# A change to a kernel

A Trainium2 kernel in raw Bass. Each change is traced through the code before it is run; then its result is given, and at the end why.

## The inputs

From the reference program:

~~~python
kernel_name = 'mk_macaron_d2_jaxref_r8_e0b0c8'
~~~

The reference program's inputs, by name, type and shape:

~~~text
L0_attn_x: float32 [4, 512, 128]
L0_attn_wq: float32 [128, 128]
L0_attn_wk: float32 [128, 128]
L0_attn_wv: float32 [128, 128]
L0_attn_out_w: float32 [128, 128]
L0_attn_out_b: float32 [128]
L0_ffn_q_node_w: float32 [15, 128]
L0_ffn_q_node_b: float32 [15]
L0_ffn_q_w1: float32 [16, 128, 64]
L0_ffn_q_b1: float32 [16, 64]
L0_ffn_q_w2: float32 [16, 64, 128]
L0_ffn_q_b2: float32 [16, 128]
L0_ffn_k_node_w: float32 [15, 128]
L0_ffn_k_node_b: float32 [15]
L0_ffn_k_w1: float32 [16, 128, 64]
L0_ffn_k_b1: float32 [16, 64]
L0_ffn_k_w2: float32 [16, 64, 128]
L0_ffn_k_b2: float32 [16, 128]
L0_ffn_v_node_w: float32 [15, 128]
L0_ffn_v_node_b: float32 [15]
L0_ffn_v_w1: float32 [16, 128, 64]
L0_ffn_v_b1: float32 [16, 64]
L0_ffn_v_w2: float32 [16, 64, 128]
L0_ffn_v_b2: float32 [16, 128]
L1_attn_norm_w: float32 [128]
L1_attn_W_in: float32 [128, 512]
L1_attn_conv_w: float32 [256, 4]
L1_attn_conv_b: float32 [256]
L1_attn_W_x: float32 [256, 96]
L1_attn_W_dt: float32 [64, 256]
L1_attn_b_dt: float32 [256]
L1_attn_A_log: float32 [256, 16]
L1_attn_D: float32 [256]
L1_attn_W_out: float32 [256, 128]
L1_ffn_gate_w: float32 [8, 128]
L1_ffn_gate_bias: float32 [8]
L1_ffn_w1: float32 [8, 256, 128]
L1_ffn_w2: float32 [8, 128, 256]
L1_ffn_w3: float32 [8, 256, 128]
L1_ffn_sw1: float32 [256, 128]
L1_ffn_sw2: float32 [128, 256]
L1_ffn_sw3: float32 [256, 128]
~~~

## The kernel

This version passes the check below. Parts that the changes do not touch are left out, as marked.

~~~python
from contextlib import ExitStack
import numpy as np
import concourse.bass as bass
from concourse import mybir
F32 = mybir.dt.float32
F32R = mybir.dt.float32r
BF16 = mybir.dt.bfloat16
ALU = mybir.AluOpType
ACT = mybir.ActivationFunctionType
AX_X = mybir.AxisListType.X
P = 128
T = 512
NT = T // P
# ... lines 14 to 18 left out
EXPERTS, MLPS = 8, 9
MSTEPS = MLPS * 2
HEADS, DH, SLOTS = 16, 8, 6
# ... lines 22 to 24 left out
HALF_ROOT = float(np.sqrt(np.float32(0.5)))
HEAD_SCALE = float(1.0 / np.sqrt(np.float32(DH)))
# ... lines 27 to 32 stand in the diff
QUADS = HEADS // 4
SLOTS_4 = [(0, 0, 4)] + [(qt, h, n) for qt, n in ((1, 2), (2, 1), (3, 1)) for h in range(0, 4, n)]
NS1 = len(SLOTS_4)
# ... lines 36 to 55 stand in the diff
POOL_STAGES = {0: "guess", 3: "rms", 8: "exp 0", 9: "exp 1", 10: "exp 2", 11: "exp 3"}
ACT_STAGES = {5: "high", 8: "exp 0"}
PE_STAGES = {4: "turn", 7: "first", 9: "second", 11: "third", 13: "fourth", 18: "weights"}
HEAD_DVE_STAGES = {0: "stats", 2: "rows", 6: "low", 7: "first", 9: "second", 10: "third", 11: "fourth", 12: "k first",
                   14: "k second", 15: "k rest", 16: "k last"}
# ... lines 61 to 64 left out
SPLITS = ["aw"] + list(range(MLPS)) + ["win"]
SPLIT_AT = {(0, i): n for n, i in enumerate(range(8, 24, 2))}
SPLIT_AT.update({(1, i): 8 + n for n, i in enumerate((10, 12, 14))})
SMALL_AT = 8
MOE_LAG = 2
ATTEND_AT = {0: [("values", 0)], 1: [("score", 2), ("turn", 1)], 3: [("turn", 2), ("score", 3)],
             5: [("weigh", 0), ("weigh", 1), ("weigh", 2), ("turn", 3)], 7: [("weigh", 3)]}
EXPS = [f"exp {t}" for t in range(NT)]
# ... lines 73 to 79 stand in the diff
        for own, ahead in ((DVE_STAGES, HEAD_DVE_STAGES), (ACT_STAGES, HEAD_ACT_STAGES), (PE_STAGES, HEAD_PE_STAGES)):
            if table is own:
                return ahead.get(i)
    if kind == "mamba":
        kept = late + ("stats", "rows", "rms", "guess")
        table = {n + 2 * (name in late): name for n, name in table.items() if name in kept}
    return table.get(i)
MAX_ROW = SLOTS * DH
class Signal:
    def __init__(self, sem, kind, per, step=1):
        self.sem, self.kind, self.per, self.step = sem, kind, per, step
        self.made = 0
    def by(self, instruction):
# ... lines 93 to 99 stand in the diff
def program(nc, A, out):
    with ExitStack() as ctx:
        def sb(name, shape, dt=F32, stack=ctx):
            return stack.enter_context(nc.sbuf_tensor(name, shape, dt))
        def sem(name):
            return ctx.enter_context(nc.semaphore(name))
        bank = ctx.enter_context(nc.psum_tensor("bank", [P, 8, T], F32))
# ... lines 107 to 110 left out
        aw = [sb(f"aw_{s}", [P, 5, P], F32R) for s in "hl"]
# ... lines 112 to 118 left out
        owT = sb("owT", [P, P])
# ... lines 120 to 133 left out
        ident = sb("ident", [P, P])
# ... lines 135 to 138 left out
        X = sb("X", [P, BATCHES, NT, P])
        xn = sb("xn", [P, 2, NT, P])
        xT = [sb(f"xT_{s}", [P, 2, T], F32R) for s in "hl"]
# ... lines 142 to 189 left out
        m_t = sb("m_t", [P, 2, T], F32, s)
        m_h = sb("m_h", [P, 3, T], F32, s)
# ... lines 192 to 211 stand in the diff
        n_xp = sb("n_xp", [P, NHALF, T + 4], F32, s)
        n_xc = sb("n_xc", [P, NHALF, T], F32, s)
# ... lines 214 to 228 left out
        stack_dram = nc.dram_tensor("stack_dram", [2, 2, P // 2, HEADS // 2, T], BF16, kind="Internal").ap()
        max_dram = nc.dram_tensor("max_dram", [QUADS, 12, T], BF16, kind="Internal").ap()
        signals = []
        def sig(name, kind, per, step=1):
            signals.append(Signal(sem(name), kind, per, step))
            return signals[-1]
# ... lines 235 to 239 left out
        rows_in = sem("rows_in")
# ... lines 241 to 247 left out
        g_var = sig("g_var", "unit", 1)
        g_rsq = sig("g_rsq", "unit", 1)
# ... lines 250 to 254 left out
        g_xl = sig("g_xl", "unit", 1)
# ... lines 256 to 287 left out
        w_lo = sig("w_lo", "once", len(SPLITS))
# ... lines 289 to 295 left out
        m_y = sig("m_y", "moe", 1)
        m_ytr = sig("m_ytr", "moe", 1)
        m_res = sig("m_res", "moe", 1)
        a_proj = sig("a_proj", "mha", 4)
        a_took = sig("a_took", "mha", 4)
        a_vpr = sig("a_vpr", "mha", 1)
# ... lines 302 to 309 stand in the diff
        a_rld = sig("a_rld", "pair", 1, 16)
        a_s1 = sig("a_s1", "mha", QUADS * NS1)
        a_m1 = sig("a_m1", "mha", QUADS * NS1)
        a_mpt = sig("a_mpt", "mha", QUADS)
        a_mtr = sig("a_mtr", "mha", QUADS)
        a_mok = sig("a_mok", "mha", QUADS)
        a_mwr = sig("a_mwr", "mha", QUADS, 16)
        a_mld = [sig(f"a_mld_{n}", "mha", 2, 16) for n in range(QUADS)]
        a_s2 = sig("a_s2", "mha", NS2)
        a_e2 = sig("a_e2", "mha", NS2)
        a_pv = sig("a_pv", "mha", 4 * NT)
        a_osb = sig("a_osb", "mha", 4)
        a_otr = sig("a_otr", "mha", 4)
        a_norm = sig("a_norm", "mha", 4)
        a_ctr = sig("a_ctr", "mha", 1)
        a_cok = sig("a_cok", "mha", 1)
        a_out = sig("a_out", "mha", 1)
# ... lines 327 to 354 left out
        n_y = sig("n_y", "mamba", 2)
        n_o = sig("n_o", "mamba", 1)
# ... lines 357 to 363 stand in the diff
            if runs_on(u):
                return
            eng.drain().then_inc(unit_done, 1)
            if u < NU - 1:
# ... lines 368 to 375 left out
        def job_bank(i):
            return (4, 5, 2, 3)[i % 4] if i < RING_OF_4 else 4 + i % 2
        def flat(ap):
            return ap.rearrange("p a b -> p (a b)")
# ... lines 380 to 382 left out
        def _(sp):
            def load(dst, src, signal):
                return sp.dma_start(dst, src).then_inc(signal, 16)
            def batch(b):
                load(X[:, b], A["x"][b].rearrange("t p d -> p t d"), x_in[b])
# ... lines 388 to 393 stand in the diff
            load(stage_rw, A["rw"], early_in)
            tree_weights(0, 0)
            load(stage_b[:], A["bias"], bias_in)
            load(block_of[:], A["block_of"], bias_in)
            tree_weights(0, 1)
            batch(1)
# ... lines 400 to 410 left out
            for side, name in enumerate(("q_rows", "k_rows")):
                for odd in range(2):
                    load(stack_dram[side, odd, MAX_ROW:], A[name][:, odd], rows_in)
            for n, what in enumerate(SPLITS):
                if n >= 2:
                    sp.wait_ge(w_lo.sem, w_lo.at(0, n - 2))
                src = A[what] if isinstance(what, str) else A["mw"][:, what * MW1:(what + 1) * MW1]
                w_in[n % 2].by(sp.dma_start(split_src(n), src))
# ... lines 419 to 457 stand in the diff
                            sp.wait_ge(m_res.sem, m_res.at(k - 1 + n, 0))
                            b = batch_of(u - 1 + n)
                            load(out[b].rearrange("t p d -> p t d"), X[:, b], x_out)
            sp.wait_ge(x_out, 16 * BATCHES)
        @block.gpsimd
        def _(pool):
# ... lines 464 to 475 left out
            def prologue(u, stage):
                if u == NU:
                    return
                kind, p = UNITS[u]
                k = kth[u]
                if stage == "guess":
                    pool.wait_ge(g_var.sem, g_var.at(u, 0))
                    g_rsq.by(nc.gpsimd.tensor_tensor(y0, ve, half[:, :, 0], ALU.pow))
                if stage == "rms" and kind == "mamba":
                    pool.wait_ge(r_var.sem, r_var.at(k, 0))
                    r_rsq.by(nc.gpsimd.tensor_tensor(y0, ve, half[:, :, 0], ALU.pow))
                if stage in EXPS and kind == "moe" and UNITS[u - 1][0] == "moe":
                    t = EXPS.index(stage)
                    pool.wait_ge(e_sub.sem, e_sub.at(k, 0))
                    e_exp.by(nc.gpsimd.tensor_tensor(gexp[:, t], euler[:, t], glog[:, t], ALU.pow))
# ... lines 491 to 496 stand in the diff
            for t in range(TREES):
                expand(t)
            pool.wait_ge(early_in, 16 * NEARLY)
            for c in range(4):
                tap(c)
            for u, (kind, p) in enumerate(UNITS):
# ... lines 503 to 520 stand in the diff
                    n_bcm.by(nc.gpsimd.tensor_copy(n_bc[32:64], n_mid[64:96]))
                    pool.wait_ge(n_bcm.sem, n_bcm.at(k, 0))
# ... lines 523 to 534 left out
        def _(act):
            def bias_part(first, src):
                b_hi.by(act.activation(parts_b[first:P], src[first:P], ACT.Copy))
            def tree_split(t, which):
                act.wait_ge(fw_in[2 * t + which], 16)
# ... lines 540 to 552 left out
            def prologue(u, stage):
                if u == NU:
                    return
                kind, p = UNITS[u]
                k = kth[u]
                if stage == "high":
                    act.wait_ge(g_tr.sem, g_tr.at(u, 0))
                    g_xh.by(act.activation(xT[0][:, p, :], bank[:, 7, :], ACT.Copy,
                                           scale=norm_w if kind == "mamba" else 1.0))
                if stage == "exp 0" and kind == "moe" and UNITS[u - 1][0] != "moe":
                    act.wait_ge(e_sub.sem, e_sub.at(k, 0))
                    for t in range(NT):
                        e_exp.by(act.activation(gexp[:, t], glog[:, t], ACT.Exp))
                if stage in HEAD_PARTS and kind == "mha":
                    side, c = divmod(HEAD_PARTS.index(stage), 3)
                    if c == 0:
                        act.wait_ge(a_rotd.sem, a_rotd.at(k, side))
                    else:
                        act.wait_ge(a_res.sem, a_res.at(k, 2 * side + c - 1))
                    if side == 1 and c == 0:
                        act.wait_ge(a_wr.sem, a_wr.at(k, 5))
                    a_prt.by(act.activation(a_parts[:, c, :], a_rot(p)[0], ACT.Copy))
            def ffn(u, k):
# ... lines 576 to 615 left out
            def probs(k, qt):
                act.wait_ge(f_max.sem, f_max.at(k, qt))
                if qt >= 2:
                    act.wait_ge(f_ptr.sem, f_ptr.at(k, qt - 2))
                f_prob.by(act.activation(f_p[:, qt % 2, :], bank[:, 5, :], ACT.Exp, bias=f_s[:, 1, qt:qt + 1],
                                         scale=LEAF_SCALE, accum_out=f_s[:, 2, qt:qt + 1]))
            def copy_pT(k, qt):
                act.wait_ge(f_ptr.sem, f_ptr.at(k, qt))
                f_pok.by(act.activation(f_pT[:, :, qt * P:(qt + 1) * P],
                                        bank[:, 6, :].rearrange("p (t q) -> p t q", t=NT), ACT.Copy))
            def moe(u, k):
                p = UNITS[u][1]
                for i in range(MSTEPS + 1):
                    if i < MSTEPS:
# ... lines 630 to 632 left out
                        elif p == 1:
                            act.wait_ge(m_hs.sem, m_hs.at(k, i - 2))
                        m_silu.by(act.activation(m_sl[:, i % 2, :], bank[:, i % 2, :], ACT.Silu))
                    hand_over(u, i - MOE_LAG * p)
# ... lines 637 to 672 stand in the diff
                    act.wait_ge(n_in.sem, n_in.at(k, m))
                    n_xps.by(act.activation(n_xp[:, m, 3:3 + T], bank[:, m, :], ACT.Copy))
# ... lines 675 to 709 left out
            def hand_over(u, i):
                if u + 1 < NU:
                    prologue(u + 1, stage_at(ACT_STAGES, i, UNITS[u + 1][0]))
# ... lines 713 to 721 left out
        def _(dve):
# ... lines 723 to 726 left out
            def tree_split(t, which):
                dve.wait_ge(fw_hi.sem, fw_hi.at(0, 2 * t + which))
# ... lines 729 to 744 left out
            def step(ins):
                steps[0] += 1
                ins.then_inc(dve_step, 1)
# ... lines 748 to 753 left out
            def stats(src):
                for t in range(NT):
                    ins = V.bn_stats(st[:, t, :], src[:, t, :])
                step(ins)
                for t in range(NT):
                    ins = V.bn_aggr(mv[:, t, :], st[:, t, :])
                step(ins)
            def prologue(u, stage):
# ... lines 762 to 771 left out
                if stage == "rows":
                    dve.wait_ge(g_var.sem, g_var.at(u, 0))
                    dve.wait_ge(g_rsq.sem, g_rsq.at(u, 0))
# ... lines 775 to 833 left out
            def ranks(cmp):
                full = [P, NT, EXPERTS, EXPERTS]
                other = gbi.unsqueeze(2).to_broadcast(full)
# ... lines 837 to 849 left out
            def add_rows(b, src, scale=1.0):
                return V.scalar_tensor_tensor(flat(X[:, b]), src, scale, flat(X[:, b]), ALU.mult, ALU.add)
            def ffn(u, k, p):
# ... lines 853 to 890 left out
            def weighted(k, b):
# ... lines 892 to 895 left out
                for qt in range(NT):
                    ins = V.scalar_tensor_tensor(X[:, b, qt, :], bank[:, 4, qt * P:(qt + 1) * P], f_s[:, 4, qt:qt + 1],
                                                 X[:, b, qt, :], ALU.mult, ALU.add)
                step(ins)
            def score_max(k, qt):
                dve.wait_ge(f_sco.sem, f_sco.at(k, qt))
                step(V.tensor_reduce(f_s[:, 0, qt:qt + 1], bank[:, 5, :], AX_X, ALU.max))
                f_max.by(V.tensor_scalar(f_s[:, 1, qt:qt + 1], f_s[:, 0, qt:qt + 1], -LEAF_SCALE, None, ALU.mult))
            def moe(u, k, p):
# ... lines 905 to 922 left out
            def mixed(k, b):
                dve.wait_ge(m_ytr.sem, m_ytr.at(k, 0))
                m_res.by(add_rows(b, bank[:, 7, :], 0.5))
                dve.wait_ge(m_res.sem, m_res.at(k, 0))
# ... lines 927 to 953 stand in the diff
                                          ALU.mult))
            def rotate(k, p, side, c):
                dve.wait_ge(a_rld.sem, a_rld.at(k // 2, 0))
                dve.wait_ge(a_proj.sem, a_proj.at(k, 2 * side + c))
                if side == 1:
                    dve.wait_ge(a_prt.sem, a_prt.at(k, 2))
                full, other = a_rot(p)
                a_took.by(V.scalar_tensor_tensor((full, other)[c], bank[:, 7, :], HEAD_SCALE if side == 0 else 1.0,
                                                 rope[:, c, :], ALU.mult, ALU.mult))
                if c == 1:
                    dve.wait_ge(a_took.sem, a_took.at(k, 2 * side + 1))
                    a_rotd.by(V.tensor_tensor(full, full, other, ALU.add))
# ... lines 966 to 979 stand in the diff
            def max_parts(k, quad):
                dve.wait_ge(a_m1.sem, a_m1.at(k, quad * NS1 + NS1 - 1))
                step(V.tensor_copy(a_mp[:, quad, :, 0, :], a_mx[:, quad]))
                step(V.tensor_tensor(a_mr[:], a_mx[:, quad], a_mp[:, quad, :, 0, :], ALU.subtract))
                step(V.tensor_copy(a_mp[:, quad, :, 1, :], a_mr[:]))
                step(V.tensor_tensor(a_mx[:, quad], a_mr[:], a_mp[:, quad, :, 1, :], ALU.subtract))
                a_mpt.by(V.tensor_copy(a_mp[:, quad, :, 2, :], a_mx[:, quad]))
            def mamba(u, k, p):
# ... lines 988 to 993 left out
                for c in range(1, 4):
                    ins = V.scalar_tensor_tensor(n_cv[:, 0, :], n_xp[:, 0, c:c + T], conv_w[:, 0, c:c + 1],
# ... lines 996 to 1045 left out
            def hand_over(u, i):
                if u + 1 < NU:
                    prologue(u + 1, stage_at(DVE_STAGES, i, UNITS[u + 1][0]))
# ... lines 1049 to 1055 left out
        def _(pe):
            mm = nc.tensor.matmul
            pe.wait_ge(early_in, 16 * NEARLY)
            def product(dst, w, x, start=True, stop=True):
                mm(dst, w[0], x[0], start=start, stop=False)
                mm(dst, w[0], x[1], start=False, stop=False)
                return mm(dst, w[1], x[0], start=False, stop=stop)
            def xs(p):
                return [xT[0][:, p, :], xT[1][:, p, :]]
            def rows(dst, src, idn):
                for t in range(NT):
                    ins = nc.tensor.transpose(dst(t), src(t), idn)
                return ins
            def back(b, src):
                return rows(lambda t: bank[:, b, t * P:(t + 1) * P], lambda t: src[:, t * P:(t + 1) * P], ident[:])
            def prologue(u, stage):
                if u == NU:
                    return
                kind, p = UNITS[u]
                k = kth[u]
                if stage == "turn":
                    pe.wait_ge(g_xn.sem, g_xn.at(u, 0))
                    src = xm[p] if kind == "mamba" else xn[:, p]
                    g_tr.by(rows(lambda t: bank[:, 7, t * P:(t + 1) * P], lambda t: src[:, t, :], ident[:]))
                if kind == "ffn":
                    if stage == "first":
                        pe.wait_ge(g_xl.sem, g_xl.at(u, 0))
                        t_sc.by(product(bank[0:96, 7, :], [rw[0][:, 0:96], rw[1][:, 0:96]], xs(p)))
                    if stage == "second":
                        pe.wait_ge(t_bit.sem, t_bit.at(k, 0))
                        t_cnt.by(mm(bank[:, 7, :], tree[:, 0, :], dbit[:], start=True, stop=True))
                    if stage in ("third", "fourth"):
                        t = ("third", "fourth").index(stage) + 1
                        pe.wait_ge(t_sel.sem, t_sel.at(k, t - 1))
                        t_cnt.by(mm(bank[:, 7, :], tree[:, t, :], dbit[:], start=True, stop=True))
                if kind == "mha" and stage in HEAD_ROTATIONS:
                    n = HEAD_ROTATIONS.index(stage)
                    if n == 0:
                        pe.wait_ge(w_lo.sem, w_lo.at(0, SPLITS.index("aw")))
                        pe.wait_ge(g_xl.sem, g_xl.at(u, 0))
                    else:
                        pe.wait_ge(a_took.sem, a_took.at(k, n - 1))
                    a_proj.by(product(bank[:, 7, :], [aw[c][:, n, :] for c in range(2)], xs(p)))
                if kind == "moe":
                    if stage == "first":
                        pe.wait_ge(g_xl.sem, g_xl.at(u, 0))
                        for t in range(NT):
                            x = [xT[c][:, p, t * P:(t + 1) * P] for c in range(2)]
                            ins = product(bank[:, 7, t * EXPERTS:(t + 1) * EXPERTS], x,
                                          [rw[0][:, 96:104], rw[1][:, 96:104]])
                        e_log.by(ins)
                    if stage == "weights":
                        pe.wait_ge(e_prt.sem, e_prt.at(k, 0))
                        tr = bank[0:96, 7, 0:T // 2].bitcast(BF16)
                        e_tr.by(rows(lambda t: tr[:, t * P:(t + 1) * P], lambda t: cparts[:, t, :], identb))
            def ready(u):
                kind, p = UNITS[u]
                pe.wait_ge(g_xl.sem, g_xl.at(u, 0))
# ... lines 1114 to 1161 left out
            def score(k, qt):
                if qt == 0:
                    pe.wait_ge(f_evl.sem, f_evl.at(k, 1))
                else:
                    pe.wait_ge(f_prob.sem, f_prob.at(k, qt - 1))
                f_sco.by(product(bank[:, 5, :], [f_q[c][:, qt * P:(qt + 1) * P] for c in range(2)],
                                 [f_k[c][:] for c in range(2)]))
            def turn(k, qt):
                pe.wait_ge(f_prob.sem, f_prob.at(k, qt))
                if qt:
                    pe.wait_ge(f_pok.sem, f_pok.at(k, qt - 1))
                f_ptr.by(rows(lambda t: bank[:, 6, t * P:(t + 1) * P],
                              lambda t: f_p[:, qt % 2, t * P:(t + 1) * P], ident[:]))
            def weigh(k, qt):
                pe.wait_ge(f_pok.sem, f_pok.at(k, qt))
                pe.wait_ge(f_vok.sem, f_vok.at(k, 0))
                for kt in range(NT):
                    ins = mm(bank[:, 4, qt * P:(qt + 1) * P], f_pT[:, kt, qt * P:(qt + 1) * P], f_v[:, kt, :],
                             start=kt == 0, stop=kt == NT - 1)
                f_pv.by(ins)
            def moe(u, k, p):
                x = xs(p)
                ready(u)
                if k == 0:
                    pe.wait_ge(w_lo.sem, w_lo.at(0, len(SPLITS) - 1))
                for i in range(MSTEPS + 2):
# ... lines 1188 to 1210 left out
                    hand_over(u, i - MOE_LAG * p)
# ... lines 1212 to 1215 left out
            def rows_of_y(k):
# ... lines 1217 to 1274 stand in the diff
            def bank_free(k, i):
# ... lines 1276 to 1296 stand in the diff
                if job == "turn":
                    pe.wait_ge(a_mpt.sem, a_mpt.at(k, n))
                    tr = bank[0:12, b, 0:T // 2].bitcast(BF16)
                    a_mtr.by(rows(lambda t: tr[:, t * P:(t + 1) * P], lambda t: flat(a_mp[:, n, t]), identb))
# ... lines 1301 to 1306 stand in the diff
                for n in range(4):
                    n_in.by(product(bank[:, n, :], [win[c][:, n, :] for c in range(2)], x))
                pe.wait_ge(n_xps.sem, n_xps.at(k, 1))
                pe.wait_ge(n_fill.sem, n_fill.at(k, 0))
                for c in range(4):
                    ins = mm(bank[:, 5, :], taps[:, c, :], n_xp[:, 1, c:c + T], start=c == 0, stop=c == 3)
                n_cvp.by(ins)
                for m in range(2):
                    pe.wait_ge(n_sil.sem, n_sil.at(k, 2 + m))
                    ins = mm(bank[0:96, 4, :], wx[:, m, :], n_xc[:, m, :], start=m == 0, stop=m == 1)
# ... lines 1317 to 1341 left out
                for t in range(NT):
                    for m in range(2):
                        ins = mm(bank[:, 6, t * P:(t + 1) * P], n_db[:, m, t * P:(t + 1) * P], wout[:, m, :],
                                 start=m == 0, stop=m == 1)
                n_o.by(ins)
            def hand_over(u, i):
                if u + 1 < NU:
                    prologue(u + 1, stage_at(PE_STAGES, i, UNITS[u + 1][0]))
# ... lines 1350 to 1354 left out
        for signal in signals:
            signal.whole()
def constants():
# ... lines 1358 to 1362 left out
    rope = np.stack([np.concatenate([cos, cos]), np.concatenate([-sin, sin])], 1)
# ... lines 1364 to 1394 left out
        for _ in range(3):
# ... lines 1396 to 1402 left out
    for n, part in enumerate(parts(slopes)):
# ... lines 1404 to 1406 left out
    for n, part in enumerate(parts(-slopes[:, None] * pos[None, :])):
# ... lines 1408 to 1454 left out
    for at, name in ((13, "conv_b"), (15, "b_dt"), (17, "D")):
        col[:, at:at + 2] = a[f"L1_attn_{name}"].reshape(NHALF, P).T
    d["gate_b"] = np.broadcast_to(a["L1_ffn_gate_bias"], (P, EXPERTS))
    d.update(fw1=fw1.reshape(P, -1), fw2=fw2.reshape(P, -1), bias=bias, rw=rw, col=col, mw=mw.reshape(P, -1), mw2=mw2)
# ... lines 1459 to 1475 left out
~~~

## The check

Each version is built for the chip and then run in the instruction-level simulator with its race detector on. The run must end, and the outputs must be finite and agree with the reference within bounds. A version can fail by a data race, a semaphore race, a deadlock, NaN or inf, wrong values, a read of memory that it has not written, or a refusal by the build. The simulator fills memory that was never written with NaN and refuses most reads of bytes that still belong to an earlier tile.

## Change 1, to the kernel above

~~~diff
--- before.py
+++ after.py
@@ -27,6 +27,7 @@
 LAYERS = ["ffn", "mha", "ffn", "moe", "mamba", "moe"]
 UNITS = [(kind, slot) for _ in range(PAIRS) for kind in LAYERS for slot in range(2)]
 PER_PAIR = 2 * len(LAYERS)
+UNITS_OF_HEADS = [u for u, (kind, _) in enumerate(UNITS) if kind == "mha"]
 COUNT = {kind: sum(1 for u in UNITS if u[0] == kind) for kind in LAYERS}
 COUNT["unit"], COUNT["pair"], COUNT["once"] = len(UNITS), PAIRS, 1
 PART_RUNS = [(0, 3, 0), (3, 2, 1), (5, 1, 2)]
@@ -36,20 +37,39 @@
 STEPS_4 = 2 * NT
 NS2 = QUADS * STEPS_4
 def heads_plan():
-    early, rate = NS1 + 11, 1.5
-    jobs = [("slot", n) for n in range(QUADS * NS1)]
-    for quad in range(QUADS):
-        jobs.insert((quad + 1) * NS1 + quad + 2, ("turn", quad))
-    plan = {-1: jobs[:early]}
-    for step in range(NS2):
-        at = [int(early + rate * (step + n)) for n in range(2)]
-        plan[step] = jobs[at[0]:at[1]]
+    def maxima(x):
+        jobs = [("slot", x, n) for n in range(QUADS * NS1)]
+        for quad in range(QUADS):
+            jobs.insert((quad + 1) * NS1 + quad + 2, ("turn", x, quad))
+        return jobs
+    plan = {step: [] for step in range(-1, 2 * NS2 + 1)}
+    first, second = maxima(0), maxima(1)
+    plan[-1] = [("vals", 0, 0)] + first[:NS1 + 11]
+    first = first[NS1 + 11:]
+    for step in range(2 * NS2):
+        count = int(1.5 * (step + 1)) - int(1.5 * step)
+        plan[step] += first[:count]
+        first = first[count:]
+        if step == NEXT_VALUES:
+            plan[step].append(("vals", 1, 0))
+        for start, stop, count in NEXT_MAXIMA:
+            if start <= step < stop:
+                plan[step] += second[:count]
+                second = second[count:]
+        x, quad = divmod(step // STEPS_4 - 1, QUADS)
         if step % STEPS_4 == 5 and step > STEPS_4:
-            plan[step].append(("rows", step // STEPS_4 - 1))
-    plan[NS2] = [("rows", QUADS - 1)]
+            plan[step].append(("rows", x, quad))
+        if step == NS2 + 7:
+            plan[step].append(("ctr", 0, 0))
+        if step == NS2 + 9:
+            plan[step].append(("out", 0, 0))
+    plan[2 * NS2] = [("rows", 1, QUADS - 1), ("ctr", 1, 0), ("out", 1, 0)]
+    assert not first and not second
     return plan
+NEXT_VALUES = 12
+NEXT_MAXIMA = [(21, 29, 2), (29, 37, 1), (37, 49, 2)]
 HEADS_PLAN = heads_plan()
-RING_OF_4 = len(HEADS_PLAN[-1]) - 8
+RING_OF_4 = len(HEADS_PLAN[-1]) - 9
 HEADS_JOBS = [job for step in sorted(HEADS_PLAN) for job in HEADS_PLAN[step]]
 DVE_STAGES = {0: "stats", 2: "rows", 4: "rms", 6: "low", 8: "first", 10: "second", 12: "third",
               14: "fourth", 15: "ranks", 16: "combine", 17: "row"}
@@ -73,7 +93,7 @@
 HEAD_PARTS = [f"{side} {c}" for side in "qk" for c in range(3)]
 HEAD_ROTATIONS = ["first", "second", "k first", "k second"]
 HEAD_RESIDUALS = ["third", "fourth", "k rest", "k last"]
-HEAD_LAG = 11
+HEAD_LAG = {0: -6, 1: 11}
 def stage_at(table, i, kind):
     late = ("turn", "high", "low")
     if kind == "mha" and table is not POOL_STAGES:
@@ -93,7 +113,7 @@
         self.made += 1
         instruction.then_inc(self.sem, self.step)
     def at(self, k, i):
-        assert 0 <= k * self.per + i and i < self.per and k < COUNT[self.kind]
+        assert 0 <= k * self.per + i < self.per * COUNT[self.kind]
         return (k * self.per + i + 1) * self.step
     def whole(self):
         assert self.made == self.per * COUNT[self.kind], (self.made, self.per, self.kind)
@@ -192,20 +212,29 @@
         m_yT = sb("m_yT", [P, T], F32, s)
         s.close()
         s = ExitStack()
-        a_q = sb("a_q", [P, HEADS // 2, T], BF16, s)
-        a_k = sb("a_k", [P, HEADS, T], BF16, s)
         a_v = sb("a_v", [P, NT, HEADS, 32], F32, s)
         a_p = sb("a_p", [P, 4, 2, T], F32, s)
-        rope = sb("rope", [P, 2, T], F32, s)
+        a_q1 = sb("a_q1", [P, HEADS // 4, T], BF16, s)
+        a_k1 = sb("a_k1", [P, HEADS // 2, T], BF16, s)
         a_o = sb("a_o", [P, T], F32, s)
         a_mx = sb("a_mx", [P, QUADS, NT, 4], F32, s)
         a_mr = sb("a_mr", [P, NT, 4], F32, s)
         a_mp = sb("a_mp", [P, QUADS, NT, 3, 4], BF16, s)
         a_rec = sb("a_rec", [P, NT, 4], F32, s)
+        sb("f_end", [P, 352], F32, s)
+        a_q0 = sb("a_q0", [P, HEADS // 4, T], BF16, s)
+        a_k0 = sb("a_k0", [P, HEADS // 2, T], BF16, s)
+        rope = sb("rope", [P, 2, T], F32, s)
+        a_vs = sb("a_vs", [P, NT, P], F32, s)
+        a_qs, a_ks = (a_q0, a_q1), (a_k0, a_k1)
         s.close()
         a_parts = R[:, 0]
         a_rows = R[:, 1, 0:2].rearrange("p a t -> p (a t)").bitcast(F32).rearrange("p (t f) -> p t f", t=NT)
         a_mT = R[0:12, 1, 2]
+        def q_of(h):
+            return a_qs[h // 8][:, h % 8 // 2, :]
+        def k_of(h):
+            return a_ks[h // 8][:, h % 8, :]
         def a_rot(p):
             return [xn[:, b].rearrange("p t d -> p (t d)") for b in (p, 1 - p)]
         s = ExitStack()
@@ -302,8 +331,10 @@
         a_rotd = sig("a_rotd", "mha", 2)
         a_prt = sig("a_prt", "mha", 6)
         a_res = sig("a_res", "mha", 4)
-        a_fill = sig("a_fill", "pair", 3)
-        a_vok = sig("a_vok", "mha", 1)
+        a_fill = sig("a_fill", "pair", 5)
+        a_vst = sig("a_vst", "mha", 1)
+        a_vok = sig("a_vok", "mha", 2)
+        a_fin = sig("a_fin", "mha", 1)
         a_wr = sig("a_wr", "mha", 12, 16)
         a_ldq = [sig(f"a_ldq_{n}", "mha", 1, 16) for n in range(2)]
         a_ldk = [sig(f"a_ldk_{n}", "mha", 2, 16) for n in range(2)]
@@ -357,7 +388,7 @@
         kth = [sum(1 for v in UNITS[:u] if v[0] == UNITS[u][0]) for u in range(len(UNITS))]
         NU = len(UNITS)
         def runs_on(u):
-            return UNITS[u] in (("ffn", 0), ("moe", 0))
+            return UNITS[u] in (("ffn", 0), ("moe", 0), ("mha", 0))
         def done_before(u):
             return 4 * sum(not runs_on(v) for v in range(u))
         def unit_end(eng, u):
@@ -388,6 +419,24 @@
             def tree_weights(t, which):
                 load(stage_fw[:, t, which, :], A[("fw1", "fw2")[which]][:, t * M1 * P:(t + 1) * M1 * P],
                      fw_in[2 * t + which])
+            def head_rows(k, side):
+                sp.wait_ge(a_prt.sem, a_prt.at(k, 3 * side + 2))
+                if k % 2 == 1:
+                    for n in range(2):
+                        sp.wait_ge(a_ldq[n].sem, a_ldq[n].at(k - 1, 0))
+                        sp.wait_ge(a_ldk[n].sem, a_ldk[n].at(k - 1, 1))
+                for slot, n, part in PART_RUNS:
+                    for odd in range(2):
+                        src = a_parts[64 * odd:64 * odd + 64]
+                        src = src[:, part:part + 1].to_broadcast([64, n, T]) if side == 0 else src[:, 0:n]
+                        dst = stack_dram[side, odd, DH * slot:DH * (slot + n)]
+                        a_wr.by(sp.dma_start(dst.rearrange("(c d) h t -> (d h) c t", c=n), src))
+            def half_rows(k, n):
+                sp.wait_ge(a_wr.sem, a_wr.at(k, 11))
+                pairs = slice(4 * n, 4 * n + 4)
+                a_ldq[n].by(sp.dma_start(a_qs[n][:], stack_dram[0].rearrange("o r h t -> (o r) h t")[:, pairs]))
+                for odd in range(2):
+                    a_ldk[n].by(sp.dma_start(a_ks[n][64 * odd:64 * odd + 64, odd::2], stack_dram[1, odd][:, pairs]))
             batch(0)
             for dst, name in ((col, "col"), (ident, "ident"), (tree, "tree")):
                 load(dst[:], A[name], early_in)
@@ -419,39 +468,36 @@
             for u, (kind, p) in enumerate(UNITS):
                 k = kth[u]
                 if kind == "mha":
-                    if k % 2 == 0:
+                    if p == 0:
                         sp.wait_ge(unit_done, done_before(u))
-                    else:
-                        sp.wait_ge(a_s2.sem, a_s2.at(k - 1, NS2 - 1))
-                    sp.wait_ge(a_wr.sem, a_wr.at(k, 11))
-                    if k == 0:
-                        sp.wait_ge(rows_in, 64)
-                    for n in range(2):
-                        pairs = slice(4 * n, 4 * n + 4)
-                        a_ldq[n].by(sp.dma_start(a_q[:, pairs], stack_dram[0].rearrange("o r h t -> (o r) h t")[:, pairs]))
-                        for odd in range(2):
-                            a_ldk[n].by(sp.dma_start(a_k[64 * odd:64 * odd + 64, 8 * n + odd:8 * n + 8:2],
-                                                     stack_dram[1, odd][:, pairs]))
+                        half_rows(k, 1)
                     for quad in range(QUADS):
                         sp.wait_ge(a_mok.sem, a_mok.at(k, quad))
+                        if p == 1:
+                            sp.wait_ge(a_mld[quad].sem, a_mld[quad].at(k - 1, 1))
                         a_mwr.by(sp.dma_start(max_dram[quad], a_mT))
                         sp.wait_ge(a_mwr.sem, a_mwr.at(k, quad))
                         for odd in range(2):
                             r = 64 * odd + MAX_ROW
-                            a_mld[quad].by(sp.dma_start(a_q[r:r + 3, 2 * quad:2 * quad + 2],
+                            a_mld[quad].by(sp.dma_start(a_qs[quad // 2][r:r + 3, 2 * (quad % 2):2 * (quad % 2) + 2],
                                                   max_dram[quad].rearrange("(c h o) t -> o c h t", c=3, o=2)[odd]))
-                if u + 1 < NU and UNITS[u + 1][0] == "mha":
+                        if p == 0 and quad in (1, 2):
+                            head_rows(k + 1, quad - 1)
+                        if p == 0 and quad == 3:
+                            sp.wait_ge(a_s2.sem, a_s2.at(k, NS2 // 2 - 1))
+                            half_rows(k + 1, 0)
+                        if p == 1 and quad == 0:
+                            sp.wait_ge(a_s2.sem, a_s2.at(k - 1, NS2 - 1))
+                            half_rows(k, 1)
+                if kind == "ffn" and u + 1 < NU and UNITS[u + 1][0] == "mha":
                     k = kth[u + 1]
-                    if k % 2 == 0:
-                        a_rld.by(sp.dma_start(rope[:], A["rope"]))
+                    a_rld.by(sp.dma_start(rope[:], A["rope"]))
                     for side in range(2):
-                        sp.wait_ge(a_prt.sem, a_prt.at(k, 3 * side + 2))
-                        for slot, n, part in PART_RUNS:
-                            for odd in range(2):
-                                src = a_parts[64 * odd:64 * odd + 64]
-                                src = src[:, part:part + 1].to_broadcast([64, n, T]) if side == 0 else src[:, 0:n]
-                                dst = stack_dram[side, odd, DH * slot:DH * (slot + n)]
-                                a_wr.by(sp.dma_start(dst.rearrange("(c d) h t -> (d h) c t", c=n), src))
+                        head_rows(k, side)
+                    if k == 0:
+                        sp.wait_ge(rows_in, 64)
+                        sp.wait_ge(w_lo.sem, w_lo.at(0, len(SPLITS) - 1))
+                    half_rows(k, 0)
                 if kind == "moe" and u % PER_PAIR >= PER_PAIR - 2:
                     if p == 1:
                         for n in range(2):
@@ -491,6 +537,11 @@
             def hand_over(u, i):
                 if u + 1 < NU:
                     prologue(u + 1, stage_at(POOL_STAGES, i, UNITS[u + 1][0]))
+            def blank(pair, n):
+                for odd in range(2):
+                    other = a_ks[n][64 * (1 - odd):64 * (1 - odd) + 64, odd::2]
+                    a_fill.by(nc.gpsimd.memset(other.bitcast(F32), 0.0))
+                    pool.wait_ge(a_fill.sem, a_fill.at(pair, 2 * n + odd))
             prologue(0, "guess")
             pool.wait_ge(bias_in, 32)
             pool.wait_ge(b_hi.sem, b_hi.at(0, 2))
@@ -503,18 +554,26 @@
                 k = kth[u]
                 if kind == "ffn":
                     prologue(u + 1, "guess")
+                    if u + 1 < NU and UNITS[u + 1][0] == "mha":
+                        if k == 1:
+                            pool.wait_ge(w_lo.sem, w_lo.at(0, len(SPLITS) - 1))
+                        blank(kth[u + 1] // 2, 0)
                 if kind == "moe":
                     for i in range(MSTEPS):
                         hand_over(u, i - MOE_LAG * p)
                 if kind == "mha":
-                    if k % 2 == 0:
-                        for odd in (1, 0):
-                            other = a_k[64 * (1 - odd):64 * (1 - odd) + 64, odd::2]
-                            a_fill.by(nc.gpsimd.memset(other.bitcast(F32), 0.0))
-                            pool.wait_ge(a_fill.sem, a_fill.at(k // 2, 1 - odd))
-                    prologue(u + 1, "guess")
-                    if k % 2 == 0:
+                    if p == 0:
+                        blank(k // 2, 1)
                         a_fill.by(nc.gpsimd.memset(a_v[:, :, :, DH:32], 1.0))
+                        prologue(u + 1, "guess")
+                    pool.wait_ge(a_vst.sem, a_vst.at(k, 0))
+                    for n, heads in enumerate((slice(0, 12), slice(12, 16))):
+                        if p == 1:
+                            pool.wait_ge(a_pv.sem, a_pv.at(k - 1, (11, 15)[n]))
+                        a_vok.by(nc.gpsimd.tensor_copy(
+                            a_v[:, :, heads, 0:DH], a_vs[:].rearrange("p t (h d) -> p t h d", d=DH)[:, :, heads]))
+                    if p == 1:
+                        prologue(u + 1, "guess")
                 if kind == "mamba":
                     n_fill.by(nc.gpsimd.memset(n_xp[:, :, 0:3], 0.0))
                     pool.wait_ge(n_mids.sem, n_mids.at(k, 0))
@@ -637,36 +696,51 @@
                 act.wait_ge(m_s2.sem, m_s2.at(k, MSTEPS - 1))
                 m_y.by(act.activation(m_yT[:], bank[:, 6, :], ACT.Copy))
             def mha(u, k):
-                hand_over(u, 5)
-                max_rows(k, 0)
+                p = UNITS[u][1]
+                if p == 0:
+                    for job, x, n in HEADS_PLAN[-1]:
+                        head_job(k, job, n)
+                        if job == "vals":
+                            hand_over(u, 5)
                 for s_ in range(NS2):
-                    g, kt = s_ // (2 * NT), s_ // 2 % NT
-                    w = T - kt * P
+                    at = NS2 * p + s_
+                    w = T - s_ // 2 % NT * P
                     act.wait_ge(a_s2.sem, a_s2.at(k, s_))
-                    if s_ >= 4:
-                        act.wait_ge(a_pv.sem, a_pv.at(k, (s_ - 4) // 2))
+                    if at >= 4:
+                        act.wait_ge(a_pv.sem, a_pv.at(k - p, (at - 4) // 2))
                     b = 2 * (s_ % 2)
                     a_e2.by(act.activation(a_p[:, s_ % 4, :, 0:w], bank[:, b:b + 2, 0:w], ACT.Exp))
-                    if s_ % 8 == 3 and g >= 1:
-                        heads_out(k, g - 1)
-                    for job, n in HEADS_PLAN[s_]:
-                        if job == "turn":
-                            max_rows(k, n)
-                    if s_ > HEAD_LAG + 5:
-                        hand_over(u, s_ - HEAD_LAG)
-                heads_out(k, 3)
-                act.wait_ge(a_ctr.sem, a_ctr.at(k, 0))
-                a_cok.by(act.activation(a_o[:], bank[:, 0, :], ACT.Copy))
-            def max_rows(k, quad):
-                act.wait_ge(a_mtr.sem, a_mtr.at(k, quad))
-                if quad >= 1:
-                    act.wait_ge(a_mwr.sem, a_mwr.at(k, quad - 1))
-                b = job_bank(HEADS_JOBS.index(("turn", quad)))
-                a_mok.by(act.activation(a_mT, bank[0:12, b, 0:T // 2].bitcast(BF16), ACT.Copy))
-            def heads_out(k, g):
-                act.wait_ge(a_pv.sem, a_pv.at(k, NT * g + NT - 1))
-                if g >= 1:
-                    act.wait_ge(a_otr.sem, a_otr.at(k, g - 1))
+                    if at % 8 == 3 and at >= 8:
+                        heads_out(k - p, at // 8 - 1)
+                    for job, x, n in HEADS_PLAN[at]:
+                        head_job(k - p + x, job, n)
+                    if s_ >= HEAD_LAG[p] + 5 and s_ >= 1:
+                        hand_over(u, s_ - HEAD_LAG[p])
+                if p == 1:
+                    heads_out(k - 1, 2 * QUADS - 1)
+                    for job, x, n in HEADS_PLAN[2 * NS2]:
+                        head_job(k, job, n)
+            def head_job(k, job, n):
+                b = job_bank(HEADS_JOBS.index((job, k % 2, n)))
+                if job == "turn":
+                    act.wait_ge(a_mtr.sem, a_mtr.at(k, n))
+                    if n >= 1 or k % 2 == 1:
+                        act.wait_ge(a_mwr.sem, a_mwr.at(k, n - 1))
+                    a_mok.by(act.activation(a_mT, bank[0:12, b, 0:T // 2].bitcast(BF16), ACT.Copy))
+                if job == "vals":
+                    act.wait_ge(a_vpr.sem, a_vpr.at(k, 0))
+                    if k % 2 == 1:
+                        act.wait_ge(a_vok.sem, a_vok.at(k - 1, 1))
+                    a_vst.by(act.activation(flat(a_vs[:]), bank[:, b, :], ACT.Copy))
+                if job == "ctr":
+                    act.wait_ge(a_ctr.sem, a_ctr.at(k, 0))
+                    a_cok.by(act.activation(a_o[:], bank[:, b, :], ACT.Copy))
+            def heads_out(k, quad):
+                act.wait_ge(a_pv.sem, a_pv.at(k, NT * quad + NT - 1))
+                if quad == QUADS:
+                    act.wait_ge(a_out.sem, a_out.at(k, 0))
+                elif quad >= 1:
+                    act.wait_ge(a_otr.sem, a_otr.at(k, quad - 1))
                 a_osb.by(act.activation(a_o[:], bank[:, 6, :], ACT.Copy))
             def mamba(u, k):
                 for m in range(2):
@@ -927,27 +1001,28 @@
             def mha(u, k, p):
                 b = batch_of(u)
                 V.tensor_tensor(X[:, b], X[:, b], out_b[:].unsqueeze(1).to_broadcast([P, NT, P]), ALU.add)
-                hand_over(u, 0)
-                dve.wait_ge(a_vpr.sem, a_vpr.at(k, 0))
-                a_vok.by(V.tensor_copy(a_v[:, :, :, 0:DH], bank[:, 6, :].rearrange("p (t h d) -> p t h d", t=NT, d=DH)))
-                hand_over(u, 2)
-                for n, (job, which) in enumerate(HEADS_PLAN[-1]):
-                    head_job(k, job, which)
-                    if n == 4:
-                        hand_over(u, 6)
+                if p == 0:
+                    hand_over(u, 0)
+                    hand_over(u, 2)
+                    for n, (job, x, which) in enumerate(HEADS_PLAN[-1]):
+                        head_job(k, job, which, b)
+                        if n == 5:
+                            hand_over(u, 6)
                 for s_ in range(NS2):
-                    for job, which in HEADS_PLAN[s_]:
-                        head_job(k, job, which)
-                    if s_ >= HEAD_LAG + 7:
-                        hand_over(u, s_ - HEAD_LAG)
-                normalise(k, QUADS - 1)
-                dve.wait_ge(a_out.sem, a_out.at(k, 0))
-                add_rows(b, bank[:, 2, :])
+                    for job, x, which in HEADS_PLAN[NS2 * p + s_]:
+                        head_job(k - p + x, job, which, b - p + x)
+                    if s_ >= HEAD_LAG[p] and s_ >= 1:
+                        hand_over(u, s_ - HEAD_LAG[p])
+                if p == 1:
+                    for job, x, which in HEADS_PLAN[2 * NS2]:
+                        head_job(k, job, which, b)
             def normalise(k, g):
                 dve.wait_ge(a_otr.sem, a_otr.at(k, g))
-                if g >= 1:
+                if g >= 1 or k % 2 == 1:
                     dve.wait_ge(a_norm.sem, a_norm.at(k, g - 1))
-                src = bank[:, job_bank(HEADS_JOBS.index(("rows", g))), :].rearrange("p (t c w) -> p t c w", t=NT, c=4)
+                if g == 0 and k % 2 == 1:
+                    dve.wait_ge(a_ctr.sem, a_ctr.at(k - 1, 0))
+                src = bank[:, job_bank(HEADS_JOBS.index(("rows", k % 2, g))), :].rearrange("p (t c w) -> p t c w", t=NT, c=4)
                 step(V.reciprocal(a_rec[:], src[:, :, :, DH]))
                 a_norm.by(V.tensor_tensor(a_rows[:, :, 32 * g:32 * g + 32].rearrange("p t (c d) -> p t c d", d=DH),
                                           src[:, :, :, 0:DH], a_rec[:].unsqueeze(3).to_broadcast([P, NT, 4, DH]),
@@ -966,14 +1041,18 @@
             def residual(k, p, side, c):
                 dve.wait_ge(a_prt.sem, a_prt.at(k, 3 * side + c))
                 a_res.by(V.tensor_tensor(a_rot(p)[0], a_rot(p)[0], a_parts[:, c, :], ALU.subtract))
-            def head_job(k, job, n):
+            def head_job(k, job, n, batch):
                 if job == "rows":
                     normalise(k, n)
+                if job == "out":
+                    dve.wait_ge(a_out.sem, a_out.at(k, 0))
+                    a_fin.by(add_rows(batch, bank[:, job_bank(HEADS_JOBS.index((job, k % 2, n))), :]))
+                    dve.wait_ge(a_fin.sem, a_fin.at(k, 0))
                 if job == "slot":
                     quad, (qt, h0, nh) = n // NS1, SLOTS_4[n % NS1]
                     w = (qt + 1) * P
                     dve.wait_ge(a_s1.sem, a_s1.at(k, n))
-                    src = bank[:, job_bank(HEADS_JOBS.index((job, n))), 0:nh * w].rearrange("p (h w) -> p h w", w=w)
+                    src = bank[:, job_bank(HEADS_JOBS.index((job, k % 2, n))), 0:nh * w].rearrange("p (h w) -> p h w", w=w)
                     a_m1.by(V.tensor_reduce(a_mx[:, quad, qt, h0:h0 + nh], src, AX_X, ALU.max, negate=True))
                     if n % NS1 == NS1 - 1:
                         max_parts(k, quad)
@@ -1217,58 +1296,53 @@
                 pe.wait_ge(m_y.sem, m_y.at(k, 0))
                 m_ytr.by(back(7, m_yT))
             def mha(u, k, p):
-                x = xs(p)
-                ready(u)
-                for t in range(NT):
-                    ins = product(bank[:, 6, t * P:(t + 1) * P], [xT[c][:, p, t * P:(t + 1) * P] for c in range(2)],
-                                  [aw[c][:, 4, :] for c in range(2)])
-                a_vpr.by(ins)
-                pe.wait_ge(a_fill.sem, a_fill.at(k // 2, 1))
-                rows_of_half(k, 0)
-                for n, (job, which) in enumerate(HEADS_PLAN[-1]):
-                    head_job(k, job, which)
-                    if n == 1:
-                        hand_over(u, 4)
-                for s_ in range(NS2 + 3):
+                if p == 0:
+                    ready(u)
+                    pe.wait_ge(a_fill.sem, a_fill.at(k // 2, 3))
+                    for n, (job, x, which) in enumerate(HEADS_PLAN[-1]):
+                        head_job(k, job, which)
+                        if n == 2:
+                            hand_over(u, 4)
+                for s_ in range(NS2 + 3 * p):
+                    at = NS2 * p + s_
                     if s_ < NS2:
                         g, kt, pair = s_ // (2 * NT), s_ // 2 % NT, s_ % 2
                         w = T - kt * P
                         if s_ % STEPS_4 == 0:
                             pe.wait_ge(a_mld[g].sem, a_mld[g].at(k, 1))
-                        if s_ >= 2:
+                        if at >= 2:
                             pe.wait_ge(a_e2.sem, a_e2.at(k, s_ - 2))
                         for n in range(2):
                             h = 4 * g + 2 * pair + n
                             b = 2 * (s_ % 2) + n
-                            mm(bank[:, b, 0:w], a_k[:, h, kt * P:(kt + 1) * P], a_q[:, h // 2, kt * P:T],
+                            mm(bank[:, b, 0:w], k_of(h)[:, kt * P:(kt + 1) * P], q_of(h)[:, kt * P:T],
                                start=True, stop=False)
                             ins = mm(bank[:, b, 0:P], identb, mask_kq, start=False, stop=True)
                         a_s2.by(ins)
-                        for job, which in HEADS_PLAN[s_]:
-                            head_job(k, job, which)
-                    if s_ >= 3 and s_ % 2 == 1:
-                        q_ = (s_ - 3) // 2
-                        g, kt = divmod(q_, NT)
-                        pe.wait_ge(a_e2.sem, a_e2.at(k, 2 * q_ + 1))
-                        if kt == 0 and g >= 1:
-                            pe.wait_ge(a_osb.sem, a_osb.at(k, g - 1))
-                        if q_ == 0:
-                            pe.wait_ge(a_vok.sem, a_vok.at(k, 0))
-                            pe.wait_ge(a_fill.sem, a_fill.at(k // 2, 2))
-                        for c in range(4):
-                            ring = (2 * q_ + c // 2) % 4
-                            ins = mm(bank[32 * c:32 * c + 32, 6, kt * P:T], a_v[:, kt, 4 * g + c, :],
-                                     a_p[:, ring, c % 2, 0:T - kt * P], start=kt == 0, stop=kt == NT - 1)
-                        a_pv.by(ins)
-                    if s_ > HEAD_LAG + 6:
-                        hand_over(u, s_ - HEAD_LAG)
-                head_job(k, "rows", QUADS - 1)
-                pe.wait_ge(a_norm.sem, a_norm.at(k, 3))
-                a_ctr.by(rows(lambda t: bank[:, 0, t * P:(t + 1) * P], lambda t: a_rows[:, t, :], ident[:]))
-                pe.wait_ge(a_cok.sem, a_cok.at(k, 0))
-                for t in range(NT):
-                    ins = mm(bank[:, 2, t * P:(t + 1) * P], a_o[:, t * P:(t + 1) * P], owT[:], start=True, stop=True)
-                a_out.by(ins)
+                        for job, x, which in HEADS_PLAN[at]:
+                            head_job(k - p + x, job, which)
+                    if at >= 3 and at % 2 == 1:
+                        weigh_heads(k - p, (at - 3) // 2)
+                    if s_ > HEAD_LAG[p] and 1 <= s_ < NS2:
+                        hand_over(u, s_ - HEAD_LAG[p])
+                if p == 1:
+                    for job, x, which in HEADS_PLAN[2 * NS2]:
+                        head_job(k, job, which)
+            def weigh_heads(k, tile):
+                quad, kt = divmod(tile, NT)
+                x, g = divmod(quad, QUADS)
+                pe.wait_ge(a_e2.sem, a_e2.at(k, 2 * tile + 1))
+                if kt == 0 and quad >= 1:
+                    pe.wait_ge(a_osb.sem, a_osb.at(k, quad - 1))
+                if tile == 0:
+                    pe.wait_ge(a_fill.sem, a_fill.at(k // 2, 4))
+                if kt == 0 and g in (0, 3):
+                    pe.wait_ge(a_vok.sem, a_vok.at(k + x, g // 3))
+                for c in range(4):
+                    ring = (2 * tile + c // 2) % 4
+                    ins = mm(bank[32 * c:32 * c + 32, 6, kt * P:T], a_v[:, kt, 4 * g + c, :],
+                             a_p[:, ring, c % 2, 0:T - kt * P], start=kt == 0, stop=kt == NT - 1)
+                a_pv.by(ins)
             def rows_of_half(k, n):
                 pe.wait_ge(a_ldq[n].sem, a_ldq[n].at(k, 0))
                 pe.wait_ge(a_ldk[n].sem, a_ldk[n].at(k, 1))
@@ -1276,21 +1350,28 @@
                 if i < RING_OF_4:
                     i -= 2
                 if i >= 2:
-                    job, n = HEADS_JOBS[i - 2]
-                    signal = {"slot": a_m1, "turn": a_mok, "rows": a_norm}[job]
-                    pe.wait_ge(signal.sem, signal.at(k, n))
+                    job, x, n = HEADS_JOBS[i - 2]
+                    signal = {"slot": a_m1, "turn": a_mok, "rows": a_norm, "vals": a_vst, "ctr": a_cok, "out": a_fin}[job]
+                    pe.wait_ge(signal.sem, signal.at(k + x, n))
             def head_job(k, job, n):
-                i = HEADS_JOBS.index((job, n))
+                i = HEADS_JOBS.index((job, k % 2, n))
                 b = job_bank(i)
-                bank_free(k, i)
+                bank_free(k - k % 2, i)
+                if job == "vals":
+                    pe.wait_ge(g_xl.sem, g_xl.at(UNITS_OF_HEADS[k], 0))
+                    p = k % 2
+                    for t in range(NT):
+                        ins = product(bank[:, b, t * P:(t + 1) * P], [xT[c][:, p, t * P:(t + 1) * P] for c in range(2)],
+                                      [aw[c][:, 4, :] for c in range(2)])
+                    a_vpr.by(ins)
                 if job == "slot":
                     quad, (qt, h0, nh) = n // NS1, SLOTS_4[n % NS1]
-                    if quad == 2 and n % NS1 == 0:
-                        rows_of_half(k, 1)
+                    if n % (2 * NS1) == 0:
+                        rows_of_half(k, quad // 2)
                     w = (qt + 1) * P
                     for c in range(nh):
                         h = 4 * quad + h0 + c
-                        mm(bank[:, b, c * w:(c + 1) * w], a_q[:, h // 2, qt * P:(qt + 1) * P], a_k[:, h, 0:w],
+                        mm(bank[:, b, c * w:(c + 1) * w], q_of(h)[:, qt * P:(qt + 1) * P], k_of(h)[:, 0:w],
                            start=True, stop=False)
                         ins = mm(bank[:, b, c * w + qt * P:(c + 1) * w], identb, mask_qk, start=False, stop=True)
                     a_s1.by(ins)
@@ -1301,6 +1382,14 @@
                 if job == "rows":
                     pe.wait_ge(a_osb.sem, a_osb.at(k, n))
                     a_otr.by(back(b, a_o))
+                if job == "ctr":
+                    pe.wait_ge(a_norm.sem, a_norm.at(k, QUADS - 1))
+                    a_ctr.by(rows(lambda t: bank[:, b, t * P:(t + 1) * P], lambda t: a_rows[:, t, :], ident[:]))
+                if job == "out":
+                    pe.wait_ge(a_cok.sem, a_cok.at(k, 0))
+                    for t in range(NT):
+                        ins = mm(bank[:, b, t * P:(t + 1) * P], a_o[:, t * P:(t + 1) * P], owT[:], start=True, stop=True)
+                    a_out.by(ins)
             def mamba(u, k, p):
                 x = xs(p)
                 ready(u)
~~~

### Trace

1. Hunks in order.
- `UNITS_OF_HEADS`: unit index of each mha unit.
- `heads_plan`: one plan of `2 * NS2` steps for both units of a pair, jobs `(job, x, n)`, new jobs vals, ctr, out; `RING_OF_4` now `len - 9`.
- `HEAD_LAG` becomes {0: -6, 1: 11}.
- `Signal.at` admits indices outside one unit.
- SBUF: `a_q`, `a_k` split into halves; pad `f_end`; new `a_vs`; `rope` moved.
- Signals: `a_fill` 5, `a_vst` 1, `a_vok` 2, `a_fin` 1.
- `runs_on`: no barrier after ("mha", 0).
- SP: `head_rows`, `half_rows`, new waits on `a_mld`, `a_s2`, `w_lo`.
- Pool: `blank`, copy `a_vs` to `a_v`.
- ACT, DVE, PE: `mha` and `head_job` follow the joint plan; `weigh_heads` writes bank 6; `bank_free` knows the new jobs.

2. Plan. NS1 = 1+2+4+4 = 11, NS2 = 32, 48 jobs per unit. `plan[-1]` holds vals, 21 slots and turn 0: 23 jobs, `RING_OF_4` = 14 (before: 22-8 = 14). The other 26 jobs run in steps 0..17; turns 1, 2, 3 of unit 0 fall at steps 2, 10, 17. `second` uses 16+8+24 = 48. Its slots 0..21 end at step 35, turn 0 is at step 27, turn 1 at 37, slot 22 (list index 23) at 36, turn 2 at 43, turn 3 at 48. Scores need `a_mld[g]` at 32, 40, 48, 56, each after its turn. The assert holds.

3. Counts. `a_fill` 2+2+1 = 5, `a_vok` 2, `a_wr` 12, `a_ldq` once and `a_ldk` twice per half. `heads_out` fires at 11, 19, ..., 59 plus the tail: 8. PE's `weigh_heads` runs tiles 0..14 in unit 0 and at = 33..65 gives 15..31. `whole()` is met.

4. Stages. For p = 0, stage s_+6 runs from 7 on all three engines (ACT: `s_ >= -1 and s_ >= 1`); 0, 2, 6, 4, 5 are handed over explicitly. vals of unit 1 at step 12 waits on `g_xl`, made at stage 6. The head ACT and PE tables are left out.

5. Deadlock through SP? Order for unit 0: `half_rows(k,1)`, quads 0, 1, `head_rows(k+1,0)`, quad 2, `head_rows(k+1,1)`, quad 3, wait `a_s2` step 15, `half_rows(k+1,0)`. The DVE table ends q stages at 11 (step 5) and k stages at 16 (step 10). The k parts wait on `a_wr.at(k,5)`, issued after quad 1 (step 2) and the q parts. Quad 2's rows are needed at step 16, quad 3's at 24. Unit 1's first slot at step 21 follows `half_rows(k+1,0)`. In unit 1, `half_rows(k,1)` waits on step 31 and is needed at 36. No cycle appears.

6. Deadlock through Pool? vals of unit 1: ACT waits `a_vok.at(k-1,1)`, made early. Pool's second copies wait `a_pv` tile 11 (step 25) and 15 (step 33); PE needs them at tile 16 (step 35) and 28. ctr 0 at 39: rows (0,3) at 37 follows `heads_out(3)` at 35. out 0 at 41; ACT's `heads_out(4)` at 43 waits `a_out`; PE's tile 20 at 43 waits for that `a_osb`. The chain is acyclic.

7. Overwriting q/k halves. Half 0 (heads 0..7) is last read at score step 15, covered by `a_s2.at(k, NS2 // 2 - 1)`; half 1 by `a_s2.at(k - 1, NS2 - 1)`. Unit 0's `a_mld` writes into half 0 were awaited by PE at steps 0 and 8, before that increment; half 1's at 16 and 24. For unit 1, `stack_dram` is rewritten only after the `a_ldq`/`a_ldk` waits in `head_rows`. `a_mld[quad]` writes rows of `a_q` after its turn, which follows the slots and `rows_of_half`. `max_dram[quad]` reuse is closed by `a_mld[quad].at(k - 1, 1)`.

8. Shared DMA semaphores. The Trainium skill, DMA: Bandwidth & Descriptors, warns that a count can be filled by a later DMA in flight. `a_wr.at(k,5)`: side 1's DMAs are issued only after the k parts that follow this wait. `a_mwr` is awaited before the next issue. `a_ldk[n]` waits for both of its loads. Does `a_parts` of unit 1 overwrite a source in flight? PE's slot 0 awaited half 0, which followed `a_wr.at(k,11)`; the q projection follows on PE. Closed.

9. `a_vs`, `a_v`. ACT writes after `a_vpr`, Pool reads after `a_vst`, ACT rewrites after `a_vok`. Pool's memset covers columns 8:32 and the copy 0:8 of each head: interleaved but disjoint bytes, with the `pow` between them. PE waits `a_fill` 4 and `a_vok`. All Pool operands are SBUF.

10. `a_o`, `a_rows`, `a_mx`. `heads_out(4)` waits `a_out`. The ctr copy into `a_o` follows `a_ctr`, `a_norm`, `a_otr`. `normalise(1,0)` waits `a_ctr.at(k - 1, 0)`. `a_mx[:, 0]` is rewritten at step 21, long after `max_parts`, whose inner ops are stepped; the last copy reads it, and turn 0 (`a_mpt`) precedes the new `a_s1`. `a_mp` likewise: the new slots follow the old turn on PE, and the Trainium skill, TensorE: Matmul & The Clock Gate, states matmuls end in program order. `a_mT` reuse waits `a_mwr.at(k, -1)`, unit 0's quad 3.

11. Banks. Jobs 12, 13 use banks 4, 5; jobs 10, 11 use banks 2, 3, which score step 1 writes. Job 14 waits on job 12; `a_m1` and `step` order DVE, so slots 9, 10 are read by then. vals 0 sits in bank 4, job 4 waits on job 0 (`a_vst`). Later jobs alternate 4, 5 with `bank_free`. Bank 6 is guarded by `a_osb.at(k, quad - 1)` across units.

12. X. The `out_b` add of unit 1 writes `X[:, b]` at the start of that unit, with no barrier now. The stats and rows reads of that batch are on DVE, earlier; rows was consumed through `g_xn`, and between rows and the add DVE has later waits on `a_proj`, which descend from `g_xn`. That chain orders them. `add_rows` of unit 1 follows its `out_b` add after some 30 steps. The add carries no increment; later DVE increments (`a_norm` into `a_ctr`, `a_cok`, `a_out`) give the chain. For unit 1, the next unit's stats at stage 0 (s_ = 11, step 43) reads batch b-1, written by out 0 at step 41 and closed by `dve.wait_ge(a_fin.sem, ...)`.

13. Early writes during ffn. `a_q0` (4 KiB), `a_k0` (8 KiB) and `rope` are written while ffn unit 1 runs. They start at 8192+16384+4096+8192+2048+256+64+384+64+1408 = 41088 bytes into the overlay. `rope` formerly began at 8192+16384+8192+16384 = 49152, now 41088+12288 = 53376. The ffn buffer sizes and `split_src` are left out, so overlap cannot be formed; `w_lo` waits cover the split staging for the first pair. The group totals 41088+12288+4096+2048 = 59520, against about 56064 before.

14. `blank` against the loads: memset covers the opposite 64 partitions of each head, the DMA the own ones: disjoint. `blank(…,0)` in later pairs follows the barrier after the previous unit on Pool, ("ffn", 0) running on; moe buffers were released at the barrier before it. Does PE read before `rows_in`? SP waits before `half_rows(k,0)`.

15. No printed line gives a certain fault. The riskiest access is the early load and memset of `a_q0`/`a_k0` beside live ffn buffers, guarded by the pad `f_end` and the `w_lo` waits; next is the reload of half 0, closed by `a_s2.at(k, NS2 // 2 - 1)`. The forecast is a pass, with a data race as the likeliest alternative.

Verdict before the run: it passes the check (chance of passing: 60 in 100).

### Result

The version failed with a data race.

~~~text
RaceCondition: Serialization hazard (Pool instruction with Q7 core 4 writing SBUF partitions 64-79 then Pool instruction with Q7 core 0 writing SBUF partitions 64-79): the earlier instruction is Pool instruction #117 and engine Pool is only synchronized with Pool instructions through #116 when the current instruction issues; two Q7 cores both reading, or both writing, the same 16 SBUF partitions at the same time can corrupt data and hang the Pool engine (seen on trn2 hardware). Make the Pool engine wait for the earlier instruction's completion before it issues the current one.
Earlier instruction:
I-671 :  PL TensorTensor wait:S[g_var]>=15 out=[dt.float32@small_set+4:[[32, 128], [1, 4]]] in=[dt.float32@small_set+8:[[32, 128], [1, 4]], dt.float32@half_set:[[32, 128], [8, 4]]] op=AluOpType.pow  update:S[g_rsq]++1
Current instruction:
I-672 :  PL Memset out=[dt.float32@a_k0_set+131072:[[2048, 64], [512, 4], [1, 256]]] mode=Const constant=0  update:S[a_fill]++1
~~~

## Trying a fix

The message names Pool instruction #117, the `ALU.pow` of stage "guess", whose start is partition 0, so core 4 writes partitions 64-79. The current Memset starts at partition 64 of `a_k0`, so core 0 writes 64-79. `g_var` >= 15 is unit 14, the second pair's first mha unit. During ffn unit 13, Pool issues `prologue(u + 1, "guess")` and then `blank(kth[u + 1] // 2, 0)`; only `k == 1` puts a wait between. The old loop `(1, 0)` cleared partitions 0-63 first and waited; the added `for odd in range(2)` starts at 64. The upper memset must follow completion of the pow. A wait on `g_rsq` before `blank` gives this in every pair. The second `blank` call follows awaited memsets, and the other added Pool operands start at 0.

~~~diff
--- before.py
+++ after.py
@@ -558,4 +558,5 @@
                         if k == 1:
                             pool.wait_ge(w_lo.sem, w_lo.at(0, len(SPLITS) - 1))
+                        pool.wait_ge(g_rsq.sem, g_rsq.at(u + 1, 0))
                         blank(kth[u + 1] // 2, 0)
                 if kind == "moe":
~~~

The pow for unit `u + 1` has just been issued on Pool, so the new wait is satisfiable and joins no cycle; for unit 14 it asks for 15. No count and no space changes. Each memset still waits for itself before the next. What remains is a fault hidden behind this one: `a_k0`, `a_q0` or `rope` may overlap buffers whose lines are left out. A pass is the likelier outcome. Chance of passing: 77 in 100.

The patched version passed the check.

The pass confirms that the missing wait was the fault. It does not show what a chip does, as the patched version was not run on one. The wait orders the two instructions for real and so cures the fault, giving up only the overlap of the `pow` with the first memset. `blank` is another place to mend: the old loop order `(1, 0)`, with its `a_fill` index changed to match, would put an awaited memset in front of the upper one.

## Why change 1 failed

The deciding rule comes from the message: two Q7 cores may not both read, or both write, the same 16 partitions at once, even in different tensors. The Trainium skill, GPSIMD Engine Reference, agrees that consecutive Pool instructions are no barrier between cores. Before the change, the awaited lower memset protected these lines, and likely also the `drain()` that `unit_end` puts after the ffn unit. The message reports corruption and hangs on trn2; this kernel was not run on a chip.

The trace in hindsight. Step 14 visited `blank` but tested it only against the DMA's bytes and the release of the moe buffers: "memset covers the opposite 64 partitions of each head, the DMA the own ones: disjoint". It never looked at the Pool instruction in front of the memset.

Its sentence that `blank(…,0)` "follows the barrier after the previous unit on Pool, ("ffn", 0) running on" speaks of a barrier that lies before the `pow`, so it orders nothing between the `pow` and the memset.

The printed code gave a hint: `blank` waits on `a_fill` after each half-partition memset, though the two write disjoint bytes.

Step 9's "with the `pow` between them" also treats a Pool instruction as a separator, which it is not; there it does no harm, because those operands all start at partition 0. Step 15's "No printed line gives a certain fault" is false: the `pow` and the memset that starts at partition 64 are both printed, and for a `k` other than 1 no wait stands between them. The line that allocates `y0` is left out, so its start at partition 0 is read from the message. Step 15 named a race as the alternative but placed it on ffn buffers; the patched version keeps that layout and passes.

To carry over. When a change adds or moves a Pool compute instruction, compare it on every trip with its neighbours on Pool, back to the last instruction whose completion Pool has awaited and on to the next such wait. If operands that both instructions write, or both read, overlap in partitions and have different start partitions, look for a wait between them that covers the earlier one's completion, even when the tensors differ. A wait on a later Pool instruction that follows the earlier one can serve, as the awaited lower memset did.
